# A change to a kernel

A Trainium2 kernel in raw Bass. Each change is traced through the code before it is run; then its result is given, and at the end why.

## The inputs

The reference program's inputs, by name, type and shape:

~~~text
x: float32 [32, 64, 256]
ctx_2048: float32 [32, 64, 256]
mask_BxS2_bk0: bool [32, 64]
L0_attn_Wq: float32 [256, 256]
L0_attn_bq: float32 [256]
L0_attn_Wk: float32 [256, 64]
L0_attn_bk: float32 [64]
L0_attn_Wv: float32 [256, 64]
L0_attn_bv: float32 [64]
L0_attn_Wo: float32 [256, 256]
L0_attn_bo: float32 [256]
L0_attn_alpha: float32 [16]
L0_xattn_gamma: float32 []
L0_ffn_Wr: float32 [8, 256]
L0_ffn_Wg: float32 [8, 176, 256]
L0_ffn_Wu: float32 [8, 176, 256]
L0_ffn_Wd: float32 [8, 256, 176]
L0_ffn_Wsg: float32 [352, 256]
L0_ffn_Wsu: float32 [352, 256]
L0_ffn_Wsd: float32 [256, 352]
L1_attn_W_in: float32 [1288, 256]
L1_attn_conv_w: float32 [768, 4]
L1_attn_conv_b: float32 [768]
L1_attn_dt_bias: float32 [8]
L1_attn_A_log: float32 [8]
L1_attn_D: float32 [8]
L1_attn_norm_weight: float32 [512]
L1_attn_W_out: float32 [256, 512]
L1_xattn_norm_w: float32 [256]
L1_xattn_wq: float32 [256, 256]
L1_xattn_wk: float32 [256, 256]
L1_xattn_wv: float32 [256, 256]
L1_xattn_wo: float32 [256, 256]
L1_xattn_wg: float32 [256, 256]
L1_ffn_gate_w: float32 [8, 256]
L1_ffn_w1: float32 [704, 256]
L1_ffn_w3: float32 [704, 256]
L1_ffn_w2: float32 [256, 704]
L1_ffn_a1: float32 [8, 16, 256]
L1_ffn_b1: float32 [8, 704, 16]
L1_ffn_a3: float32 [8, 16, 256]
L1_ffn_b3: float32 [8, 704, 16]
L1_ffn_a2: float32 [8, 16, 704]
L1_ffn_b2: float32 [8, 256, 16]
~~~

## The kernel

This version passes the check below. Parts that the changes do not touch are left out, as marked.

~~~python
from contextlib import ExitStack
import numpy as np
import concourse.bass as bass
from concourse import mybir
F32 = mybir.dt.float32
BF16 = mybir.dt.bfloat16
ALU = mybir.AluOpType
ACT = mybir.ActivationFunctionType
AX = mybir.AxisListType
ds = bass.ds
P = 128
B, T, D = 32, 64, 256
NTOK = B * T
TILES = NTOK // P
# ... lines 15 to 25 left out
    def __init__(self, eng, sem, per, it=0):
        self.eng, self.sem, self.per, self.it, self.n = eng, sem, per, it, 0
# ... lines 28 to 30 left out
    def wait(self, back=0):
# ... lines 32 to 65 left out
        self.live = i is not None or 0 <= c < TILES
# ... lines 67 to 79 left out
class TileNorm:
# ... lines 81 to 93 left out
    def variance_power(self, gp, x):
        gp.wait_ge(self.mv_done, x.t + 1)
        gp.sem_inc(self.k.passed, 1)
        gp.tensor_scalar(self.rstd[x.v][:], self.mv[x.v][:, 1:2], EPS, None, ALU.add).then_inc(self.eps_done, 1)
        gp.wait_ge(self.eps_done, x.t + 1)
        gp.tensor_tensor(self.rstd[x.v][:], self.rstd[x.v][:], self.k.mhalf[:, 0:1], ALU.pow).then_inc(self.rstd_done, 1)
# ... lines 100 to 132 left out
def layer0_attention(k):
    nc, io, sem = k.nc, k.io, k.sem
    k.kparts = nc.dram_tensor("kparts", (TILES, 3, 3, 8, P // 8, D), BF16, kind="Internal").ap()
    with ExitStack() as ctx:
# ... lines 137 to 143 left out
        factor, cos, sin = sb("factor", [P, H20]), sb("cos", [P, HD]), sb("sin", [P, HD])
        causal = sb("causal", [P, T], BF16)
        qk, sq = many(2, "qk", [P, H20, HD]), many(2, "sq", [P, H20, HD])
        ss, nrm, sc = many(2, "ss", [P, H20]), many(2, "nrm", [P, H20]), many(2, "sc", [P, H20])
        turned, rot, qkr = many(2, "turned", [P, H20, HD]), many(2, "rot", [P, H20, HD]), many(2, "qkr", [P, 2 * HEADS, HD])
        qT, kbd = many(2, "qT", [P, 2, P]), many(2, "kbd", [P, 4, 4, T])
        sm, mx, pr = many(2, "sm", [P, 16, T]), many(2, "mx", [P, 16]), many(2, "pr", [P, 8, P])
        pt, vbd = many(2, "pt", [P, 8, P]), many(4, "vbd", [P, 2, GROUPS, 2, HD + 1])
        rc, yn, yT = many(2, "rc", [P, 16]), many(2, "yn", [P, 16, HD]), many(2, "yT", [P, KD, P])
        c_in, c_parts = many(3, "c", [P, D]), many(3, "cparts", [P, 3, D], BF16)
        r = many(2, "r", [P, D])
        stats, mv, rstd = many(2, "stats", [P, 6]), many(2, "mv", [P, 2]), many(2, "rstd", [P, 1])
        qkv_ps, tr = k.ps("a_qkv", [P, 512], F32, ctx), k.ps("a_tr", [P, 4, P], F32, ctx)
        s_ps, pt_ps = k.ps("a_s", [P, 2, 512], F32, ctx), k.ps("a_pt", [P, 8, P], F32, ctx)
        y_ps, o_all = k.ps("a_y", [P, 512], F32, ctx), k.ps("a_o", [P, 4, P], F32, ctx)
        o_ps, o_tr = o_all[:, 0:KD, :].rearrange("p a b -> p (a b)"), o_all[:, KD:2 * KD, :]
        proj_in, const, resid_in, ctx_in = sem("a_projection_in"), sem("a_const_in"), sem("a_resid_in"), sem("a_ctxT_in")
        x_in = [sem(f"a_x_in{c}") for c in range(NCHUNK)]
        c_loaded, c_written = ([sem(f"a_{n}{v}") for v in range(3)] for n in ("context_in", "parts_written"))
        FILLS, filled = 13, sem("a_rows_filled")
        bo_full, bo_out, resid_ready = sem("a_bo_full"), sem("a_bo_out"), sem("a_resid_ready")
        qkv_full, sq_out, qk_out, v_out = sem("a_qkv_full"), sem("a_sq_out"), sem("a_qk_out"), sem("a_v_out")
        summed, rooted, normed, rot_steps, rotated = sem("a_summed"), sem("a_rooted"), sem("a_normed"), sem("a_rot_steps"), sem("a_rotated")
        qk_turned, qT_out, kbd_out = sem("a_qk_turned"), sem("a_qT_out"), sem("a_kbd_out")
        s_full, max_done, shifted, exped = sem("a_s_full"), sem("a_max_done"), sem("a_shifted"), sem("a_exped")
        pt_full, pt_out, y_full, rc_done, y_out = sem("a_pt_full"), sem("a_pt_out"), sem("a_y_full"), sem("a_rc_done"), sem("a_y_out")
        y_turned, yT_out, o_full, o_out = sem("a_y_turned"), sem("a_yT_out"), sem("a_o_full"), sem("a_o_out")
        stats_done, mv_done, eps_done, rstd_done = sem("a_stats_done"), sem("a_mv_done"), sem("a_eps_done"), sem("a_rstd_done")
        rn_done, rn_turned, rT_out = sem("a_rn_done"), sem("a_rn_turned"), sem("a_rT_out")
        vbd_zero, vbd_set, parts_steps, split = sem("a_vbd_zero"), sem("a_vbd_set"), sem("a_parts_steps"), sem("a_context_split")
# ... lines 174 to 180 stand in the diff
            @block.sync
            def _(sp):
                def chunk_in(c):
                    sp.dma_start(k.residT[:, :, c * CHUNK:(c + 1) * CHUNK], io["xT"][:, :, c * CHUNK:(c + 1) * CHUNK]).then_inc(x_in[c], 16)
                def context_in(t):
                    if t >= 3:
                        sp.wait_ge(split, t - 2)
                    sp.dma_start(c_in[t % 3][:], io["ctx_dg"][:, t, :]).then_inc(c_loaded[t % 3], 16)
                def parts_out(t):
                    sp.wait_ge(split, t + 1)
                    for j in range(3):
                        sp.dma_start(k.kparts[t, j].rearrange("i d g f -> (d g) i f"),
                                     c_parts[t % 3][:, j, :].unsqueeze(1).broadcast_to([P, 3, D])).then_inc(c_written[t % 3], 16)
                for dst, src in proj_consts:
                    sp.dma_start(dst[:], io[src]).then_inc(proj_in, 16)
                chunk_in(0)
                context_in(0)
                sp.dma_start(k.resid[:], io["x"]).then_inc(resid_in, 16)
                chunk_in(1)
                context_in(1)
                for s in range(SLOTS):
                    if live(s + 2):
                        context_in(s + 2)
                    if s in (1, 2):
                        chunk_in(s + 1)
                    if s == 3:
                        sp.dma_start(k.ctxT[:], io["ctxT"]).then_inc(ctx_in, 16)
                    if live(s - 1):
                        parts_out(s - 1)
# ... lines 210 to 219 left out
            def _(gp):
                def with_bias(t):
                    gp.tensor_tensor(k.resid[:, t, :], k.resid[:, t, :], bo_all[:], ALU.add).then_inc(resid_ready, 1)
                def variance_power(t):
                    v = t % 2
                    gp.wait_ge(mv_done, t + 1)
                    if t >= 2:
                        gp.wait_ge(rn_done, t - 1)
                    gp.tensor_scalar(rstd[v][:], mv[v][:, 1:2], EPS, None, ALU.add).then_inc(eps_done, 1)
                    gp.wait_ge(eps_done, t + 1)
                    gp.tensor_tensor(rstd[v][:], rstd[v][:], k.mhalf[:, 0:1], ALU.pow).then_inc(rstd_done, 1)
                def norms(t):
                    v = t % 2
                    gp.wait_ge(summed, t + 1)
                    gp.tensor_tensor(nrm[v][:], ss[v][:], k.phalf[:, 0:H20], ALU.pow).then_inc(rooted, 1)
                    gp.wait_ge(rooted, t + 1)
                    gp.tensor_scalar(nrm[v][:], nrm[v][:], 1e-6, None, ALU.add).then_inc(normed, 1)
                def parts(t):
                    c, p, n = c_in[t % 3], c_parts[t % 3], 4 * t
                    gp.wait_ge(c_loaded[t % 3], 16 * (t // 3 + 1))
                    if t >= 3:
                        gp.wait_ge(c_written[t % 3], 48 * (t // 3))
                    gp.tensor_copy(p[:, 0, :], c[:]).then_inc(parts_steps, 1)
                    gp.wait_ge(parts_steps, n + 1)
                    gp.tensor_tensor(c[:], c[:], p[:, 0, :], ALU.subtract).then_inc(parts_steps, 1)
                    gp.wait_ge(parts_steps, n + 2)
                    gp.tensor_copy(p[:, 1, :], c[:]).then_inc(parts_steps, 1)
                    gp.wait_ge(parts_steps, n + 3)
                    gp.tensor_tensor(c[:], c[:], p[:, 1, :], ALU.subtract).then_inc(parts_steps, 1)
                    gp.wait_ge(parts_steps, n + 4)
                    gp.tensor_copy(p[:, 2, :], c[:]).then_inc(split, 1)
                for v in range(4):
                    gp.memset(vbd[v][:], 0.0).then_inc(vbd_zero, 1)
                gp.wait_ge(vbd_zero, 4)
                for v in range(4):
# ... lines 255 to 271 stand in the diff
                    act.dma_start(dst[:], io[src]).then_inc(const, 16)
                def weights_out(t):
                    act.wait_ge(pt_full, t + 1)
                    if t >= 2:
                        act.wait_ge(y_full, t - 1)
                    act.activation(pt[t % 2][:], pt_ps[:], ACT.Copy).then_inc(pt_out, 1)
                def projected(t):
                    act.wait_ge(qkv_full, t + 1)
                    if t >= 2:
                        act.wait_ge(rotated, 2 * (t - 1))
                    flat = qkv_ps[:, 0:NQK].rearrange("p (h d) -> p h d", d=HD)
                    act.activation(sq[t % 2][:], flat, ACT.Square).then_inc(sq_out, 1)
                    act.activation(qk[t % 2][:], flat, ACT.Copy).then_inc(qk_out, 1)
                    v4 = qkv_ps[:, NQK:NQK + 2 * NV].rearrange("p (b g d) -> p b g d", b=2, g=GROUPS)
                    if t >= 4:
                        act.wait_ge(y_full, t - 3)
                    for h2 in range(2):
                        rows = slice(h2 * T, (h2 + 1) * T)
                        act.activation(vbd[t % 4][rows, :, :, h2, 0:HD], v4[rows], ACT.Copy).then_inc(v_out, 1)
                def turned_out(t):
                    act.wait_ge(rn_turned, t + 1)
                    act.activation(k.residT[:, :, t * P:(t + 1) * P], tr[:, 0:KD, :], ACT.Copy).then_inc(rT_out, 1)
                def y_turned_out(t):
                    act.wait_ge(y_turned, t + 1)
                    if t >= 2:
                        act.wait_ge(o_full, t - 1)
                    act.activation(yT[t % 2][:], o_tr, ACT.Copy).then_inc(yT_out, 1)
                def exps(t):
                    act.wait_ge(shifted, t + 1)
                    if t >= 2:
                        act.wait_ge(pt_full, t - 1)
                    act.activation(pr[t % 2][:].rearrange("p a b -> p (a b)"), sm[t % 2][:].rearrange("p a b -> p (a b)"),
                                   ACT.Exp).then_inc(exped, 1)
                def queries_keys(t):
                    act.wait_ge(qk_turned, t + 1)
                    if t >= 2:
                        act.wait_ge(s_full, t - 1)
                    act.activation(qT[t % 2][:], tr[:, 0:2, :], ACT.Copy).then_inc(qT_out, 1)
                    kT = tr[:, 2:4, :].rearrange("p h (b s) -> p (h b) s", b=2)
                    for j in range(4):
                        act.activation(kbd[t % 2][:, :, j, :], kT, ACT.Copy, scale=k.headmask[:, j:j + 1]).then_inc(kbd_out, 1)
# ... lines 313 to 318 stand in the diff
                        projected(s)
# ... lines 320 to 335 stand in the diff
                def softmax(t):
                    v = t % 2
                    s = s_ps[:].rearrange("p r (h s) -> p (r h) s", s=T)
                    dve.wait_ge(s_full, t + 1)
                    dve.tensor_reduce(mx[v][:], s, AX.X, ALU.max).then_inc(max_done, 1)
                    dve.wait_ge(max_done, t + 1)
                    if t >= 2:
                        dve.wait_ge(exped, t - 1)
                    dve.tensor_tensor(sm[v][:], s, mx[v][:].unsqueeze(2).broadcast_to([P, 16, T]), ALU.subtract).then_inc(shifted, 1)
                def squares(t):
                    dve.wait_ge(sq_out, t + 1)
                    if t >= 2:
                        dve.wait_ge(rooted, t - 1)
                    dve.tensor_reduce(ss[t % 2][:], sq[t % 2][:], AX.X, ALU.add).then_inc(summed, 1)
                def apply(t):
                    v = t % 2
                    dve.wait_ge(rstd_done, t + 1)
                    dve.tensor_scalar(k.resid[:, t, :], r[v][:], mv[v][:, 0:1], rstd[v][:], ALU.subtract, ALU.mult).then_inc(rn_done, 1)
                def rotate(t):
                    v, full, n = t % 2, [P, H20, HD], 6 * t
                    half = [slice(0, HALF), slice(HALF, HD)]
                    dve.wait_ge(qk_out, t + 1)
                    if t >= 2:
                        dve.wait_ge(qk_turned, t - 1)
                    dve.tensor_tensor(rot[v][:], qk[v][:], cos[:].unsqueeze(1).broadcast_to(full), ALU.mult).then_inc(rot_steps, 1)
                    for a in range(2):
                        dve.tensor_tensor(turned[v][:, :, half[a]], qk[v][:, :, half[1 - a]],
                                          sin[:, half[a]].unsqueeze(1).broadcast_to([P, H20, HALF]), ALU.mult).then_inc(rot_steps, 1)
                    dve.wait_ge(normed, t + 1)
                    dve.reciprocal(sc[v][:], nrm[v][:]).then_inc(rot_steps, 1)
                    dve.wait_ge(rot_steps, n + 3)
                    dve.tensor_tensor(rot[v][:], rot[v][:], turned[v][:], ALU.add).then_inc(rot_steps, 1)
                    dve.wait_ge(rot_steps, n + 4)
                    dve.tensor_tensor(sc[v][:], sc[v][:], factor[:], ALU.mult).then_inc(rot_steps, 1)
                    dve.wait_ge(rot_steps, n + 6)
                    dve.tensor_tensor(qkr[v][:, 0:HEADS, :], rot[v][:, 0:HEADS, :], sc[v][:, 0:HEADS].unsqueeze(2).broadcast_to([P, HEADS, HD]),
                                      ALU.mult).then_inc(rotated, 1)
                    dve.tensor_tensor(qkr[v][:, HEADS:2 * HEADS, :].rearrange("p (g j) d -> p g j d", j=4),
                                      rot[v][:, HEADS:H20, :].unsqueeze(2).broadcast_to([P, GROUPS, 4, HD]),
                                      sc[v][:, HEADS:H20].unsqueeze(2).unsqueeze(3).broadcast_to([P, GROUPS, 4, HD]), ALU.mult).then_inc(rotated, 1)
                def quotient(t):
                    v = t % 2
                    y = y_ps[:, 0:16 * (HD + 1)].rearrange("p (h d) -> p h d", d=HD + 1)
                    dve.wait_ge(y_full, t + 1)
                    dve.reciprocal(rc[v][:], y[:, :, HD]).then_inc(rc_done, 1)
                    dve.wait_ge(rc_done, t + 1)
                    if t >= 2:
                        dve.wait_ge(y_turned, t - 1)
                    dve.tensor_tensor(yn[v][:], y[:, :, 0:HD], rc[v][:].unsqueeze(2).broadcast_to([P, 16, HD]), ALU.mult).then_inc(y_out, 1)
                def sums(t):
                    v = t % 2
                    dve.wait_ge(o_full, t + 1)
                    dve.wait_ge(resid_ready, t + 1)
                    dve.tensor_tensor(r[v][:], o_ps, k.resid[:, t, :], ALU.add).then_inc(o_out, 1)
                    dve.wait_ge(o_out, t + 1)
                    dve.bn_stats(stats[v][:], r[v][:]).then_inc(stats_done, 1)
                    dve.wait_ge(stats_done, t + 1)
                    if t >= 2:
# ... lines 394 to 411 stand in the diff
                    if t % TPC == 0:
                        pe.wait_ge(x_in[t // TPC], 16)
                    if t >= 1:
                        pe.wait_ge(qk_out, t)
                        pe.wait_ge(v_out, 2 * t)
                    for kd in range(KD):
                        pe.matmul(qkv_ps[:, 0:NQK], k.residT[:, kd, t * P:(t + 1) * P], wqkv[:, kd, 0:NQK], start=(kd == 0), stop=False)
                    pe.matmul(qkv_ps[:, 0:NQK], k.ones[0:1, :], biasrow[0:1, 0:NQK], start=False, stop=True)
                    for b in range(2):
                        for h2 in range(2):
                            for kd in range(KD):
                                ins = pe.matmul(qkv_ps[h2 * T:(h2 + 1) * T, NQK + b * NV:NQK + (b + 1) * NV],
                                                k.residT[:, kd, t * P + b * T:t * P + (b + 1) * T], wqkv[:, kd, NQK:NQK + NV],
                                                start=(kd == 0), stop=(kd == KD - 1))
                    ins.then_inc(qkv_full, 1)
                def scores(t):
                    pe.wait_ge(kbd_out, 4 * (t + 1))
                    pe.wait_ge(qT_out, t + 1)
                    if t >= 1:
                        pe.wait_ge(shifted, t)
                    for r2 in range(2):
                        pe.matmul(s_ps[:, r2, :], k.identb[:], causal[:].unsqueeze(1).broadcast_to([P, 8, T]), start=True, stop=False)
                    for r2 in range(2):
                        rows = slice(r2 * 64, r2 * 64 + 64)
                        for hh in range(2):
                            for b in range(2):
                                ins = pe.matmul(s_ps[b * T:(b + 1) * T, r2, hh * 256:(hh + 1) * 256],
                                                qT[t % 2][rows, hh, b * T:(b + 1) * T],
                                                kbd[t % 2][rows, hh * 2 + b, :, :].rearrange("p h s -> p (h s)"),
                                                start=False, stop=(hh == 1))
                    ins.then_inc(s_full, 1)
                def weights(t):
                    pe.wait_ge(exped, t + 1)
                    if t >= 1:
                        pe.wait_ge(pt_out, t)
                    for c in range(8):
                        ins = pe.transpose(pt_ps[:, c, :], pr[t % 2][:, c, :], k.ident[:])
                    ins.then_inc(pt_full, 1)
                def mix(t):
                    pe.wait_ge(pt_out, t + 1)
                    if t >= 1:
                        pe.wait_ge(y_out, t)
                    for c in range(8):
                        g = (c // 2 % 2) * 2 + c // 4
                        for b in range(2):
                            ins = pe.matmul(y_ps[b * T:(b + 1) * T, c * 34:(c + 1) * 34], pt[t % 2][:, c, b * T:(b + 1) * T],
                                            vbd[t % 4][:, b, g, :, :].rearrange("p h d -> p (h d)"), start=True, stop=True)
# ... lines 459 to 465 stand in the diff
                        ins = pe.transpose(tr[:, kd, :], k.resid[:, t, kd * P:(kd + 1) * P], k.ident[:])
                    ins.then_inc(rn_turned, 1)
                def turn_y(t):
                    pe.wait_ge(y_out, t + 1)
                    if t >= 1:
                        pe.wait_ge(o_out, t)
                    for kd in range(KD):
                        ins = pe.transpose(o_tr[:, kd, :], yn[t % 2][:].rearrange("p h d -> p (h d)")[:, kd * P:(kd + 1) * P], k.ident[:])
                    ins.then_inc(y_turned, 1)
                def output(t):
                    pe.wait_ge(yT_out, t + 1)
                    for c in range(KD):
                        ins = pe.matmul(o_ps, yT[t % 2][:, c, :], wo[:, c, :], start=(c == 0), stop=(c == KD - 1))
                    ins.then_inc(o_full, 1)
                def turn_queries_keys(t):
# ... lines 481 to 488 stand in the diff
                pe.wait_ge(proj_in, 16 * len(proj_consts))
                for s in range(SLOTS):
                    if live(s - 3):
# ... lines 492 to 497 stand in the diff
                        pe.wait_ge(const, 16 * len(consts))
                        pe.matmul(o_ps, k.ones[0:1, :], borow[:], start=True, stop=False)
# ... lines 500 to 515 stand in the diff
    ROWS = 9 * DT
    SCALE = float(DT) ** -0.5
    STEPS = G // 2
    LAG = STEPS + 6
    HEADS_2 = G // 2
    qparts = nc.dram_tensor("qparts", (TILES, 3, DT, G, L), BF16, kind="Internal").ap()
    with ExitStack() as ctx:
        def sb(name, shape, dt=F32):
            return k.sb("b_" + name, shape, dt, ctx)
        def many(count, name, shape, dt=F32):
            return [sb(f"{name}{v}", shape, dt) for v in range(count)]
        gamma = sb("gamma", [P, 1])
        xp, rest = many(2, "xp", [P, 3, L], BF16), sb("rest", [P, L])
        qs, ks = many(3, "qs", [P, G, L], BF16), many(3, "ks", [P, G, L], BF16)
        vt = many(2, "vt", [P, KD, G, 32])
        nm, nrest, mp = many(2, "nm", [P, 2 * G]), many(2, "nrest", [P, 2 * G]), many(2, "mp", [P, 3, 2 * G], BF16)
        mt = many(2, "mt", [96, P], BF16)
        pr = many(8, "pr", [P, KD, L])
        os_ = many(2, "os", [P, 4, L])
        nd = many(3, "nd", [P, 4, L])
        stats, mv, rstd = many(2, "stats", [P, 6]), many(2, "mv", [P, 2]), many(2, "rstd", [P, 1])
        s1 = [k.ps(f"b_s1{n}", [P, 2, 2, L], F32, ctx) for n in range(2)]
        s2 = [k.ps(f"b_s2{n}", [P, KD, L], F32, ctx) for n in range(2)]
        o_ps, tr = k.ps("b_o", [P, 2, L], F32, ctx), k.ps("b_tr", [P, 4, P], F32, ctx)
        trb = tr[:, 0, :].bitcast(BF16)[:, 0:P]
        const, preset, vt_set, gp_steps = sem("b_const_in"), sem("b_preset"), sem("b_vt_set"), sem("b_gp_steps")
        split, vt_done = sem("b_split"), sem("b_vt_done")
        written = [sem(f"b_q_written{v}") for v in range(2)]
        placed = [[sem(f"b_qk_placed{v}{h}") for h in range(2)] for v in range(3)]
        s1_full, s1_out, m_split, m_steps = sem("b_s1_full"), sem("b_s1_out"), sem("b_m_split"), sem("b_m_steps")
# ... lines 546 to 552 left out
        rn_turned, rT_out = sem("b_rn_turned"), sem("b_rT_out")
# ... lines 554 to 556 left out
        def live(t):
            return 0 <= t < TILES
        with nc.Block() as block:
# ... lines 560 to 615 left out
            def _(gp):
                def parts(t):
                    x, xs, n = xp[t % 2], k.resid[:, t, :], 4 * t
                    if t >= 2:
                        gp.wait_ge(written[t % 2], 48 * (t // 2))
                    gp.tensor_copy(x[:, 0, :], xs).then_inc(gp_steps, 1)
                    gp.wait_ge(gp_steps, n + 1)
                    gp.tensor_tensor(rest[:], xs, x[:, 0, :], ALU.subtract).then_inc(gp_steps, 1)
                    gp.wait_ge(gp_steps, n + 2)
                    gp.tensor_copy(x[:, 1, :], rest[:]).then_inc(gp_steps, 1)
                    gp.wait_ge(gp_steps, n + 3)
                    gp.tensor_tensor(rest[:], rest[:], x[:, 1, :], ALU.subtract).then_inc(gp_steps, 1)
                    gp.wait_ge(gp_steps, n + 4)
                    gp.tensor_copy(x[:, 2, :], rest[:]).then_inc(split, 1)
# ... lines 630 to 636 left out
                def sums(t):
                    x = nd[t % 3]
                    gp.wait_ge(rec_done, t + 1)
                    gp.tensor_tensor(x[:, 0, :], x[:, 0, :], x[:, 1, :], ALU.mult).then_inc(quot_done, 1)
                    gp.wait_ge(quot_done, t + 1)
                    gp.tensor_tensor(x[:, 2, :], x[:, 0, :], k.resid[:, t, :], ALU.add).then_inc(r_done, 1)
# ... lines 643 to 650 left out
                parts(0)
                parts(1)
# ... lines 653 to 656 left out
                for s in range(TILES + 4):
                    if live(s + 2):
                        parts(s + 2)
                    if live(s - 1):
                        values(s - 1)
                    if live(s - 3):
                        sums(s - 3)
# ... lines 664 to 708 left out
            def _(act):
                def exps(x, g):
                    act.wait_ge(s2_full, G * x + g + 1)
                    if g % 4 == 0 and 4 * x + g // 4 >= 2:
                        act.wait_ge(pv_done, 4 * x + g // 4 - 1)
                    act.activation(pr[g % 8][:], s2[g % 2][:], ACT.Exp, scale=SCALE).then_inc(s2_out, 1)
# ... lines 715 to 724 left out
                def turned_out(t):
                    act.wait_ge(rn_turned, t + 1)
                    act.activation(k.residT[:, :, t * P:(t + 1) * P], tr[:, 0:KD, :], ACT.Copy).then_inc(rT_out, 1)
                for step in range(LAST):
# ... lines 729 to 732 left out
                    if live(x):
                        exps(x, 2 * j)
# ... lines 735 to 738 left out
                    if live(x):
                        exps(x, 2 * j + 1)
                    if n == TURN_AT and live(s - 4):
                        turned_out(s - 4)
            @block.tensor
            def _(pe):
# ... lines 745 to 755 left out
                def turn_maxima(t):
                    pe.wait_ge(m_split, t + 1)
                    if live(t - 4):
                        pe.wait_ge(rT_out, t - 3)
# ... lines 760 to 784 left out
                def turn(t):
                    pe.wait_ge(rn_done, t + 1)
                    pe.wait_ge(mt_out, min(t + 4, TILES))
                    if t >= 1:
                        pe.wait_ge(rT_out, t)
# ... lines 790 to 806 left out
class ChunkNorm:
# ... lines 808 to 827 left out
    def variance_power(self, gp, c, u):
        gp.wait_ge(self.mv_done, c + 1)
        gp.sem_inc(self.k.passed, 1)
        gp.tensor_scalar(self.rstd[u][:], self.mv[u][:, :, 1], EPS, None, ALU.add).then_inc(self.eps_done, 1)
        gp.wait_ge(self.eps_done, c + 1)
        gp.tensor_tensor(self.rstd[u][:], self.rstd[u][:], self.k.mhalf[:, 0:TPC], ALU.pow).then_inc(self.rstd_done, 1)
# ... lines 834 to 853 left out
def choose_two(dve, st, logits, best, cand, top, masks, maxima, descending):
    E = logits.shape[-1]
# ... lines 856 to 872 left out
def three_parts(dve, st, parts, value):
    for j in range(3):
        st.wait()
        st.done(dve.tensor_copy(parts[j], value))
        if j < 2:
            st.wait()
            st.done(dve.tensor_tensor(value, value, parts[j], ALU.subtract))
# ... lines 880 to 892 left out
def layer0_experts(k, w):
    nc, io, sem = k.nc, k.io, k.sem
    E, F = NE, EF
# ... lines 896 to 898 left out
    with ExitStack() as ctx:
# ... lines 900 to 905 left out
        before, steps16, slot_no = tables[:, 0:64].rearrange("p (e f) -> p e f", e=E), tables[:, 64:80], tables[:, 80:120]
# ... lines 907 to 911 left out
        both, run = sb("both", [P, TILES, E], BF16), many(2, "run", [P, TILES, E])
# ... lines 913 to 948 left out
        rn_done, rn_turned, rT_out = sem("c_rn_done"), sem("c_rn_turned"), sem("c_rT_out")
        def live(s):
            return 0 <= s < XSLOTS
        with nc.Block() as block:
# ... lines 953 to 974 left out
            def _(gp):
# ... lines 976 to 983 left out
                def variance_power(c):
                    u = c % 2
                    gp.wait_ge(mv_done, TPC * (c + 1))
                    gp.tensor_scalar(rstd[u][:], mv[u][:, :, 1], EPS, None, ALU.add).then_inc(eps_done, 1)
                    gp.wait_ge(eps_done, c + 1)
                    gp.tensor_tensor(rstd[u][:], rstd[u][:], k.mhalf[:, 0:TPC], ALU.pow).then_inc(rstd_done, 1)
                    gp.wait_ge(rstd_done, c + 1)
                    gp.tensor_tensor(shift[u][:], mv[u][:, :, 0], rstd[u][:], ALU.mult).then_inc(product_done, 1)
                    gp.wait_ge(product_done, c + 1)
                    gp.tensor_scalar(shift[u][:], shift[u][:], -1.0, None, ALU.mult).then_inc(shift_done, 1)
# ... lines 994 to 1002 left out
                for c in range(NCHUNK):
                    variance_power(c)
            @block.scalar
            def _(act):
# ... lines 1007 to 1017 left out
                def turned_out(t):
                    act.wait_ge(rn_turned, t + 1)
                    act.activation(k.residT[:, :, t * P:(t + 1) * P], xt_ps[t % 2], ACT.Copy).then_inc(rT_out, 1)
# ... lines 1021 to 1051 left out
                for t in range(TILES):
                    apply(t)
                    if t >= 1:
                        turned_out(t - 1)
                turned_out(TILES - 1)
# ... lines 1057 to 1178 left out
            def _(pe):
# ... lines 1180 to 1235 left out
                def turn_back(t):
                    pe.wait_ge(rn_done, t + 1)
                    if t >= 2:
                        pe.wait_ge(rT_out, t - 1)
                    for kd in range(KD):
                        ins = pe.transpose(xt_ps[t % 2][:, kd, :], k.resid[:, t, kd * P:(kd + 1) * P], k.ident[:])
                    ins.then_inc(rn_turned, 1)
# ... lines 1243 to 1280 left out
                for t in range(TILES):
                    turn_back(t)
def layer1_state_space(k):
# ... lines 1284 to 1287 left out
    SLOTS = TILES + 7
# ... lines 1289 to 1299 left out
    for s in range(-1, SLOTS):
# ... lines 1301 to 1305 left out
    with ExitStack() as ctx:
# ... lines 1307 to 1342 left out
        def live(q):
            return 0 <= q < TILES
        with nc.Block() as block:
# ... lines 1346 to 1355 left out
            def _(gp):
# ... lines 1357 to 1372 left out
                def variance_power(q):
                    v = q % 4
                    gp.wait_ge(mv_done, q + 1)
                    if q >= 4:
                        gp.wait_ge(rn_done, q - 3)
                    gp.tensor_scalar(rstd[v][:], mv[v][:, 1:2], EPS, None, ALU.add).then_inc(eps_done, 1)
                    gp.wait_ge(eps_done, q + 1)
                    gp.tensor_tensor(rstd[v][:], rstd[v][:], k.mhalf[:, 0:1], ALU.pow).then_inc(rstd_done, 1)
                    gp.wait_ge(rstd_done, q + 1)
                    gp.tensor_tensor(shift[v][:], mv[v][:, 0:1], rstd[v][:], ALU.mult).then_inc(product_done, 1)
                    gp.wait_ge(product_done, q + 1)
                    gp.tensor_scalar(shift[v][:], shift[v][:], -1.0, None, ALU.mult).then_inc(shift_done, 1)
# ... lines 1385 to 1393 left out
                for s in range(SLOTS):
# ... lines 1395 to 1398 left out
                    if live(s - 3):
                        variance_power(s - 3)
            @block.scalar
            def _(act):
# ... lines 1403 to 1466 left out
                for s in range(SLOTS):
# ... lines 1468 to 1480 left out
            def _(dve):
# ... lines 1482 to 1570 left out
                for s in range(SLOTS):
# ... lines 1572 to 1587 left out
            def _(pe):
# ... lines 1589 to 1672 left out
                for s in range(SLOTS):
# ... lines 1674 to 1705 left out
def layer1_cross_attention(k, w):
# ... lines 1707 to 1709 left out
    with ExitStack() as ctx:
# ... lines 1711 to 1727 left out
        vbd_zero, vbd_set = sem("e_vbd_zero"), sem("e_vbd_set")
        qk_full, qT_out, kbd_out = sem("e_qk_full"), sem("e_qT_out"), sem("e_kbd_out")
# ... lines 1730 to 1735 left out
        rstd_done, rn_done, rn_turned, rT_out = sem("e_rstd_done"), sem("e_rn_done"), sem("e_rn_turned"), sem("e_rT_out")
        SLOTS = TILES + 6
        def live(t):
            return 0 <= t < TILES
        with nc.Block() as block:
            @block.gpsimd
            def _(gp):
# ... lines 1743 to 1747 left out
                def variance_power(t):
                    v = t % 2
                    gp.wait_ge(mv_done, t + 1)
                    if t >= 2:
                        gp.wait_ge(rn_done, t - 1)
                    gp.tensor_scalar(rstd[v][:], mv[v][:, 1:2], EPS, None, ALU.add).then_inc(eps_done, 1)
                    gp.wait_ge(eps_done, t + 1)
                    gp.tensor_tensor(rstd[v][:], rstd[v][:], k.mhalf[:, 0:1], ALU.pow).then_inc(rstd_done, 1)
# ... lines 1756 to 1759 left out
                for v in range(4):
                    for h2 in range(2):
                        gp.memset(vbd[v][h2 * T:(h2 + 1) * T, :, :, h2, HD:], 1.0).then_inc(vbd_set, 1)
                gp.wait_ge(vbd_set, 8)
                for s in range(SLOTS):
                    if live(s - 5):
                        variance_power(s - 5)
# ... lines 1767 to 1769 left out
            def _(act):
# ... lines 1771 to 1774 left out
                def turned_out(t):
                    act.wait_ge(rn_turned, t + 1)
                    act.activation(k.residT[:, :, t * P:(t + 1) * P], pt_ps[:, 0:KD, :], ACT.Copy).then_inc(rT_out, 1)
                def exps(t):
                    act.wait_ge(shifted, t + 1)
                    act.wait_ge(fac_done, t + 1)
                    if t >= 2:
                        act.wait_ge(pt_full, t - 1)
                    act.activation(pr[t % 2][:].rearrange("p a b -> p (a b)"), sm[t % 2][:].rearrange("p a b -> p (a b)"),
                                   ACT.Exp, scale=fac[:, t:t + 1]).then_inc(exped, 1)
                def queries_keys_out(t):
# ... lines 1786 to 1790 left out
                    for j in range(4):
                        act.activation(kbd[t % 2][:, :, j, :], kT, ACT.Copy, scale=k.headmask[:, j:j + 1]).then_inc(kbd_out, 1)
# ... lines 1793 to 1797 left out
                def y_turned_out(t):
                    act.wait_ge(y_turned, t + 1)
                    if t >= 2:
                        act.wait_ge(o_full, t - 1)
                    act.activation(yT[t % 2][:], o_tr, ACT.Copy).then_inc(yT_out, 1)
# ... lines 1803 to 1815 left out
                for s in range(SLOTS):
                    if live(s - 6):
                        turned_out(s - 6)
                    if live(s - 2):
                        exps(s - 2)
# ... lines 1821 to 1824 left out
                    if live(s - 4):
                        y_turned_out(s - 4)
                    if live(s + 1):
                        square(s + 1)
                    if live(s):
                        if s == 0:
                            act.wait_ge(vbd_set, 8)
                        values_gate_out(s)
            @block.vector
            def _(dve):
# ... lines 1835 to 1850 left out
                def quotient(t):
                    v = t % 2
                    y = y_ps[:, 0:16 * (HD + 1)].rearrange("p (h d) -> p h d", d=HD + 1)
                    dve.wait_ge(y_full, t + 1)
                    dve.tensor_scalar(total[v][:], y[:, :, HD], TINY, None, ALU.max).then_inc(total_done, 1)
                    dve.wait_ge(total_done, t + 1)
                    dve.reciprocal(total[v][:], total[v][:]).then_inc(rc_done, 1)
                    dve.wait_ge(rc_done, t + 1)
                    if t >= 2:
                        dve.wait_ge(y_turned, t - 1)
                    dve.tensor_tensor(yn[v][:], y[:, :, 0:HD], total[v][:].unsqueeze(2).broadcast_to([P, 16, HD]), ALU.mult).then_inc(y_out, 1)
                def sums(t):
                    v = t % 2
                    dve.wait_ge(o_full, t + 1)
                    dve.wait_ge(vg_out, 3 * (t + 1))
                    if t >= 2:
                        dve.wait_ge(rn_done, t - 1)
                    dve.scalar_tensor_tensor(r[v][:], gate[t % 6][:], 1.0, o_ps, ALU.add, ALU.mult).then_inc(o_out, 1)
                    dve.wait_ge(o_out, t + 1)
                    dve.tensor_tensor(r[v][:], r[v][:], k.resid[:, t, :], ALU.add).then_inc(r_done, 1)
                    dve.wait_ge(r_done, t + 1)
                    dve.bn_stats(stats[v][:], r[v][:]).then_inc(stats_done, 1)
                    dve.wait_ge(stats_done, t + 1)
                    if t >= 2:
                        dve.wait_ge(rstd_done, t - 1)
                    dve.bn_aggr(mv[v][:], stats[v][:]).then_inc(mv_done, 1)
# ... lines 1877 to 1882 left out
                for s in range(SLOTS):
# ... lines 1884 to 1887 left out
                    if live(s - 3):
                        quotient(s - 3)
                    if live(s - 4):
                        sums(s - 4)
            @block.tensor
            def _(pe):
                def queries_keys(t):
                    cols = slice(t * P, (t + 1) * P)
                    if t >= 1:
                        pe.wait_ge(kbd_out, 4 * t)
# ... lines 1898 to 1913 left out
                def scores(t):
                    pe.wait_ge(kbd_out, 4 * (t + 1))
# ... lines 1916 to 1929 left out
                def weights(t):
# ... lines 1931 to 1933 left out
                    if t >= 4:
                        pe.wait_ge(rT_out, t - 3)
# ... lines 1936 to 1961 left out
                def turn_back(t):
                    pe.wait_ge(rn_done, t + 1)
                    pe.wait_ge(pt_out, min(t + 4, TILES))
                    if t >= 1:
                        pe.wait_ge(rT_out, t)
                    for kd in range(KD):
                        ins = pe.transpose(pt_ps[:, kd, :], k.resid[:, t, kd * P:(kd + 1) * P], k.ident[:])
                    ins.then_inc(rn_turned, 1)
                pe.wait_ge(pre_done, 2 * KD + 2)
                for s in range(SLOTS):
# ... lines 1972 to 1985 left out
                    if live(s - 5):
                        turn_back(s - 5)
def layer1_experts(k, w):
    nc, io, sem = k.nc, k.io, k.sem
    E, F = 8, 704
# ... lines 1991 to 1994 left out
    with ExitStack() as ctx:
# ... lines 1996 to 2047 left out
        with nc.Block() as block:
# ... lines 2049 to 2057 left out
            def _(gp):
                def variance_power(q):
                    v = q % 4
                    gp.wait_ge(mv_done, q + 1)
                    gp.tensor_scalar(rstd[v][:], mv[v][:, 1:2], EPS, None, ALU.add).then_inc(eps_done, 1)
                    gp.wait_ge(eps_done, q + 1)
                    gp.tensor_tensor(rstd[v][:], rstd[v][:], k.mhalf[:, 0:1], ALU.pow).then_inc(rstd_done, 1)
                for g in range(STEPS + 1):
                    c, m = divmod(g, HT)
                    if m >= 3 and c >= 1:
                        variance_power(TPC * (c - 1) + m - 3)
                    if m == 0 and c >= 2:
                        variance_power(TPC * (c - 2) + 3)
                for t in range(TPC):
                    variance_power(TPC * (NCHUNK - 1) + t)
# ... lines 2073 to 2130 left out
            def _(dve):
# ... lines 2132 to 2178 left out
                def sums(q, bank):
                    v = q % 4
                    dve.wait_ge(o_full, q + 1)
                    dve.tensor_tensor(r[v][:], bank[:, 0:D], k.resid[:, q, :], ALU.add).then_inc(r_done, 1)
                    dve.wait_ge(r_done, q + 1)
                    dve.bn_stats(stats[v][:], r[v][:]).then_inc(stats_done, 1)
                    dve.wait_ge(stats_done, q + 1)
                    dve.bn_aggr(mv[v][:], stats[v][:]).then_inc(mv_done, 1)
# ... lines 2187 to 2207 left out
                parts = pieces[:, :, 2 * E:].rearrange("p t (n j) -> p t n j", n=2)
                three_parts(dve, st, [parts[:, :, :, j] for j in range(3)], wk[:])
# ... lines 2210 to 2215 left out
                for g in range(STEPS + 1):
# ... lines 2217 to 2222 left out
                    if q >= 0:
                        sums(q, o_ps[q % 2])
# ... lines 2225 to 2242 left out
                for t in range(TPC):
                    sums(first + t, tail[t])
# ... lines 2245 to 2389 left out
def experts_layout(f, out, rows_to_parts):
# ... lines 2391 to 2394 left out
    E, F, FS = NE, EF, SHARED
# ... lines 2396 to 2426 left out
    same = row[:, None] // T == row[None, :] // T
# ... lines 2428 to 2441 left out
def lora_layout(f, out, rows_to_parts):
    E, R, F = 8, 16, 704
# ... lines 2444 to 2524 left out
~~~

## The check

Each version is built for the chip and then run in the instruction-level simulator with its race detector on. The run must end, and the outputs must be finite and agree with the reference within bounds. A version can fail by a data race, a semaphore race, a deadlock, NaN or inf, wrong values, a read of memory that it has not written, or a refusal by the build. The simulator fills memory that was never written with NaN and refuses most reads of bytes that still belong to an earlier tile.

## Change 1, to the kernel above

~~~diff
--- before.py
+++ after.py
@@ -174,7 +174,7 @@
         proj_consts = ((wqkv, "a_wqkv"), (biasrow, "a_bias"))
         consts = ((factor, "a_factor"), (cos, "cos"), (sin, "sin"), (k.headmask, "headmask"), (causal, "a_mask"),
                   (wo, "a_wo"), (borow, "a_bo"), (bvcol, "a_bvcol"))
-        SLOTS = TILES + 6
+        SLOTS = TILES + 7
         def live(t):
             return 0 <= t < TILES
         with nc.Block() as block:
@@ -255,17 +255,19 @@
                     for h2 in range(2):
                         gp.memset(vbd[v][h2 * T:(h2 + 1) * T, :, :, h2, HD:], 1.0).then_inc(vbd_set, 1)
                 for s in range(SLOTS):
-                    if live(s - 5):
-                        variance_power(s - 5)
+                    if live(s):
+                        if s == 0:
+                            gp.wait_ge(vbd_set, 8)
+                        parts(s)
                     if live(s - 3):
                         if s == 3:
                             gp.wait_ge(resid_in, 16)
                             gp.wait_ge(bo_out, 1)
                         with_bias(s - 3)
+                    if live(s - 5):
+                        variance_power(s - 5)
                     if live(s):
                         norms(s)
-                    if live(s):
-                        parts(s)
             @block.scalar
             def _(act):
                 for dst, src in consts:
@@ -313,6 +315,8 @@
                 for s in range(SLOTS):
                     if live(s - 3):
                         weights_out(s - 3)
+                    if live(s - 6):
+                        turned_out(s - 6)
                     if live(s):
                         if s == 0:
                             act.wait_ge(vbd_set, 8)
@@ -320,16 +324,14 @@
                     if s == 2:
                         act.wait_ge(bo_full, 1)
                         act.activation(bo_all[:], o_ps, ACT.Copy).then_inc(bo_out, 1)
-                    if live(s - 2):
-                        exps(s - 2)
-                    if live(s - 4):
-                        y_turned_out(s - 4)
-                    if live(s - 5):
-                        turned_out(s - 5)
                     if live(s - 1):
                         if s == 1:
                             act.wait_ge(const, 16 * len(consts))
                         queries_keys(s - 1)
+                    if live(s - 4):
+                        y_turned_out(s - 4)
+                    if live(s - 2):
+                        exps(s - 2)
             @block.vector
             def _(dve):
                 dve.wait_ge(const, 16 * len(consts))
@@ -394,18 +396,18 @@
                         dve.wait_ge(rstd_done, t - 1)
                     dve.bn_aggr(mv[v][:], stats[v][:]).then_inc(mv_done, 1)
                 for s in range(SLOTS):
+                    if live(s - 1):
+                        rotate(s - 1)
+                    if live(s - 5):
+                        sums(s - 5)
                     if live(s - 2):
                         softmax(s - 2)
                     if live(s):
                         squares(s)
+                    if live(s - 3):
+                        quotient(s - 3)
                     if live(s - 5):
                         apply(s - 5)
-                    if live(s - 1):
-                        rotate(s - 1)
-                    if live(s - 3):
-                        quotient(s - 3)
-                    if live(s - 4):
-                        sums(s - 4)
             @block.tensor
             def _(pe):
                 def project(t):
@@ -459,7 +461,7 @@
                     ins.then_inc(y_full, 1)
                 def turn_back(t):
                     pe.wait_ge(rn_done, t + 1)
-                    pe.wait_ge(kbd_out, min(4 * (t + 4), 4 * TILES))
+                    pe.wait_ge(kbd_out, min(4 * (t + 5), 4 * TILES))
                     if t >= 1:
                         pe.wait_ge(rT_out, t)
                     for kd in range(KD):
@@ -481,8 +483,8 @@
                     pe.wait_ge(rotated, 2 * (t + 1))
                     if t >= 1:
                         pe.wait_ge(kbd_out, 4 * t)
-                    if t >= 4:
-                        pe.wait_ge(rT_out, t - 3)
+                    if t >= 5:
+                        pe.wait_ge(rT_out, t - 4)
                     for c in range(4):
                         ins = pe.transpose(tr[:, c, :], qkr[t % 2][:, 8 * c:8 * c + 8, :].rearrange("p h d -> p (h d)"), k.ident[:])
                     ins.then_inc(qk_turned, 1)
@@ -492,6 +494,8 @@
                         weights(s - 3)
                     if live(s - 2):
                         scores(s - 2)
+                    if live(s - 6):
+                        turn_back(s - 6)
                     if live(s):
                         project(s)
                     if s == 1:
@@ -500,16 +504,14 @@
                         for c in range(KD):
                             ins = pe.matmul(o_ps, bvcol[:, c:c + 1].broadcast_to([P, P]), wo[:, c, :], start=False, stop=(c == KD - 1))
                         ins.then_inc(bo_full, 1)
+                    if live(s - 1):
+                        turn_queries_keys(s - 1)
                     if live(s - 4):
                         turn_y(s - 4)
                     if live(s - 3):
                         mix(s - 3)
-                    if live(s - 5):
-                        turn_back(s - 5)
                     if live(s - 4):
                         output(s - 4)
-                    if live(s - 1):
-                        turn_queries_keys(s - 1)
 def layer0_cross_attention(k):
     nc, io, sem = k.nc, k.io, k.sem
     G, DT, L = P // 8, 8, D
~~~

### Trace

1. Hunks in the diff's order.
- `SLOTS` goes from `TILES + 6` to `TILES + 7`, 22 to 23 trips with `TILES` = 16.
- GpSimd order becomes `parts(s)`, `with_bias(s-3)`, `variance_power(s-5)`, `norms(s)`, with a `vbd_set >= 8` wait at s = 0. It touches `c_in`, `c_parts`, `resid`, `rstd`, `nrm`.
- ACT order becomes `weights_out(s-3)`, `turned_out(s-6)`, `projected(s)`, the bias copy, `queries_keys(s-1)`, `y_turned_out(s-4)`, `exps(s-2)`. `turned_out` moves one slot later.
- DVE order becomes `rotate(s-1)`, `sums(s-5)`, `softmax(s-2)`, `squares(s)`, `quotient(s-3)`, `apply(s-5)`. `sums` moves one slot later.
- `turn_back` waits on `kbd_out` for t + 5 tiles, and `turn_queries_keys` on `rT_out` for t - 4, from t = 5. Both concern the bank `tr`.
- PE order becomes `weights(s-3)`, `scores(s-2)`, `turn_back(s-6)`, `project(s)`, the bias group, `turn_queries_keys(s-1)`, `turn_y(s-4)`, `mix(s-3)`, `output(s-4)`.

2. Slot range. The latest stage is `turn_back(s-6)`/`turned_out(s-6)`; tile 15 falls at s = 21, inside 0..22. At s = 22 every offset from 0 to 6 gives a tile of at least 16, so `live` is false throughout. No tile is dropped.

3. `tr`, first question: can `turn_back(t)` overwrite query/key columns that ACT still reads? At slot s, t = s - 6 and PE has issued turns up to tile s - 2. The wait is `4 * (t + 5)` = 4(s - 1), which the fourth `kbd` copy of tile s - 2 reaches. At s = 6: t = 0, value 20, tiles 0..4, exactly those turned. At s = 12: t = 6, value 44, tiles 0..10. At s = 17: t = 11, value 64. At s = 21: t = 15, the `min` gives 64. All the query and key reads of `tr` up to there sit before that increment on ACT, whose queue the Trainium skill (PSUM page) calls strict FIFO.

4. `tr`, opposite direction. `turn_queries_keys(t)` at slot t + 1 follows `turn_back(t - 5)`. Its wait `rT_out >= t - 4` counts tiles 0..t - 5. For t = 5, s = 6: value 1, after `turn_back(0)`. For t = 15, s = 16: value 11, after `turn_back(10)`. For t = 4 no turn back has run, so the guard `t >= 5` fits. From s = 17 only `turn_back` writes, and `rT_out >= t` separates those. The bank is always handed over by a full wait.

5. Does the handover cycle? At s = 6 PE issues `turn_back(0)`: `rn_done >= 1` comes from `apply(0)` in DVE slot 5, and `kbd_out >= 20` from ACT slot 5. PE then runs `project(6)` and waits in `turn_queries_keys(5)` for `rT_out >= 1`. ACT in slot 6 runs `weights_out(3)`, fed by `weights(3)` already issued, then `turned_out(0)`. Its copy precedes `queries_keys(5)`, so that wait is met without a cycle.

6. The rest of PE slot s. `weights(s-3)` needs `exped` from ACT slot s - 1, now that slot's last job, which itself needs only `softmax(s-3)` from DVE slot s - 1. `scores(s-2)` needs `kbd_out` and `shifted` from slot s - 1. `project(s)` needs `qk_out`, `v_out` from slot s - 1. `turn_queries_keys(s-1)` needs `rotated >= 2s`, the first DVE job of slot s. `turn_y(s-4)` needs `o_out >= s - 4`, that is `sums(s-5)`, second on DVE. `mix(s-3)` needs `pt_out`, first on ACT. `output(s-4)` needs `yT_out`, after `queries_keys(s-1)` on ACT, whose turn PE issued earlier. None waits on a later PE job.

7. DVE slot s. `rotate(s-1)` needs `qk_out >= s` and `normed >= s` from slot s - 1. `sums(s-5)` needs `o_full >= s - 4`, from `output(s-5)` in PE slot s - 1, and `resid_ready >= s - 4`, given in GpSimd slot s - 2. `softmax(s-2)` follows `scores(s-2)`, `squares(s)` follows `projected(s)`, `quotient(s-3)` follows `mix(s-3)`. `mix(s-3)` needs `pt_out` and the DVE's previous `quotient`. `apply(s-5)` needs `variance_power(s-5)`, which GpSimd reaches before `norms(s)` and which `sums(s-5)` feeds. GpSimd's `norms(s)` needs `squares(s)`, ahead of `apply` on DVE. No cycle appears there.

8. GpSimd and SP. `parts(s)` waits for `context_in(s)`, issued by SP in slot s - 2 or the prologue, and for `c_written` from `parts_out(s-3)` in SP slot s - 2. For t = 3 the value is 48, three DMAs of 16. `context_in(t)` for t = 3 needs `split >= 1`, from `parts(0)`. The new wait `vbd_set >= 8` is met by 4 × 2 own memsets. With `bo_out` at s = 3: ACT copies at s = 2 after `projected(2)`, and PE's bias group at s = 1 precedes `project(2)`. That also closes.

9. Does the later `sums` upset the o bank? `o_ps` and `o_tr` share one 2 KiB bank. `output(s-5)` fills it, `sums(s-5)` reads it on DVE in slot s, and `turn_y(s-4)` waits `o_out >= t`, the same count. Then ACT reads `o_tr`, and `output` waits `yT_out >= t + 1`. The first `turn_y(0)` at s = 4 needs `y_out >= 1`, which descends from `pt_out` on ACT in slot 3, behind the bias copy of slot 2. PE, ACT and DVE never hold this bank together. In `output` both matmuls are adjacent with `start=(c == 0)`, so no other flag clear splits the group.

10. Two-deep buffers under the new order.
- `r`, `mv`: `sums(t)` in slot t + 5 waits `o_full >= t + 1` from `output(t)`, which follows `turn_back(t-2)` on PE in slot t + 4 and so its wait `rn_done >= t - 1`, raised by `apply(t-2)`. GpSimd's read of `mv` is closed by `rstd_done >= t - 1`, and `rstd` reuse by `rn_done >= t - 1`.
- `sq`: `projected(t)` waits `rotated >= 2 * (t - 1)`. `rotate(t-2)` runs in DVE slot t - 1, after `squares(t-2)` of slot t - 2, so that read is covered too; `qk` is covered directly.
- `nrm`: `norms(t)` needs `squares(t)`, which is behind `rotate(t-2)` and even `rotate(t-1)` on DVE.
- `sm`, `pr`, `qT`, `kbd`, `yn`, `yT`, `pt` are guarded by `exped`, `pt_full`, `s_full`, `y_turned`, `o_full` and `y_full` counts for t - 2. `vbd` is four deep, with `y_full >= t - 3`.

11. Same-engine reads after writes: the Trainium skill (VectorE page) says the DRAIN does not make these safe. `sums` waits on `o_out` and `stats_done` internally; `apply` follows `rstd_done`, which descends from `mv_done`. `rotate` keeps its `rot_steps` waits, n + 3, n + 4 and n + 6. Reordering whole functions leaves each wait inside its function.

12. `residT` and `resid`. `turned_out(t)` writes its tile in slot t + 6, after `rn_turned`, which PE raises long after `project(t)` read it. `apply(t)` writes `resid` after `sums(t)` read it, through `mv_done` and `rstd_done`; `turn_back` waits `rn_done`. Constants: `queries_keys(0)` still meets the `const` wait at s = 1, and DVE waits `const` at its top.

13. Neighbours on PE: `scores` ends on row groups at 64 in `s_ps`, and `turn_back` then writes `tr`, a different bank. No two row tiles newly meet in one bank. Semaphores keep one producing engine each, with unchanged counts.

14. Forecast. The riskiest access is `turn_back(t)` writing `tr` while queries and keys are copied out; `pe.wait_ge(kbd_out, min(4 * (t + 5), 4 * TILES))` matches the new issue order exactly, and `rT_out >= t - 4` matches the return. No fault was found on the printed lines, so a pass is expected.

Verdict before the run: it passes the check (chance of passing: 93 in 100).

### Result

The version passed the check. It also gave the right result on a Trainium2 chip.

## Why change 1 passed

A near version failed with a data race:

~~~text
RaceCondition: Serialization hazard (Pool instruction with Q7 core 0 writing SBUF partitions 64-79 then Pool instruction with Q7 core 4 writing SBUF partitions 64-79): the earlier instruction is Pool instruction #25 and engine Pool is only synchronized with Pool instructions through #17 when the current instruction issues; two Q7 cores both reading, or both writing, the same 16 SBUF partitions at the same time can corrupt data and hang the Pool engine (seen on trn2 hardware). Make the Pool engine wait for the earlier instruction's completion before it issues the current one.
Earlier instruction:
[cut]
~~~

From that version to this one:

~~~diff
--- before.py
+++ after.py
@@ -257,4 +257,6 @@
                 for s in range(SLOTS):
                     if live(s):
+                        if s == 0:
+                            gp.wait_ge(vbd_set, 8)
                         parts(s)
                     if live(s - 3):
@@ -314,4 +316,6 @@
                     if live(s - 3):
                         weights_out(s - 3)
+                    if live(s - 6):
+                        turned_out(s - 6)
                     if live(s):
                         if s == 0:
@@ -329,6 +333,4 @@
                     if live(s - 2):
                         exps(s - 2)
-                    if live(s - 6):
-                        turned_out(s - 6)
             @block.vector
             def _(dve):
@@ -493,4 +495,6 @@
                     if live(s - 2):
                         scores(s - 2)
+                    if live(s - 6):
+                        turn_back(s - 6)
                     if live(s):
                         project(s)
@@ -501,6 +505,4 @@
                             ins = pe.matmul(o_ps, bvcol[:, c:c + 1].broadcast_to([P, P]), wo[:, c, :], start=False, stop=(c == KD - 1))
                         ins.then_inc(bo_full, 1)
-                    if live(s - 6):
-                        turn_back(s - 6)
                     if live(s - 1):
                         turn_queries_keys(s - 1)
~~~

The place most open to breaking is GpSimd's first job. The setup ends with `gp.memset(vbd[v][h2 * T:(h2 + 1) * T, :, :, h2, HD:], 1.0)`; for `h2 = 1` the operand starts at partition 64, so Q7 core 0 writes 64-79. `parts(0)` then copies over all 128 partitions, where core 4 writes 64-79.

The rule comes from the message: two cores must not both write the same 16 partitions at once. The Trainium skill's GPSIMD page adds that consecutive Pool instructions are no barrier between cores.

In the kernel before the change, `norms(0)` was the first live Pool job. Its `gp.wait_ge(summed, t + 1)` follows `squares(0)`, then ACT's `projected(0)`, which comes after `act.wait_ge(vbd_set, 8)`. So the memsets were complete by a roundabout path.

The change puts `parts(0)` first. Its only early wait, `c_loaded`, counts a DMA and says nothing of the memsets. The near version lacked `gp.wait_ge(vbd_set, 8)`, and Pool was synchronised only through #17 when #25 was still open. The message gives no code lines; #25 is likely one of the `h2 = 1` memsets and the later instruction `parts(0)`'s first copy. Eight memsets each add 1, so the wait at 8 covers all of them. The `tr` handover also closes: `kbd_out` at `4 * (t + 5)` matches tiles turned through t + 4.

The trace in hindsight. The forecast was right, but the trace ranked the `tr` bank as riskiest and passed over what the new wait protects. Step 8 took `gp.wait_ge(vbd_set, 8)` only as a possible deadlock; its count of 4 × 2 is right, yet the memsets against `parts(0)` were never compared.

Step 6 is false in "which itself needs only `softmax(s-3)`": `exps` also waits `pt_full >= t - 1` from t = 2, met by `weights(t - 2)`, so no cycle follows.

The counts in steps 3 and 4 recompute correctly: 20, 44, 64 and 1, 11. Step 11 tested same-engine order only on DVE, leaving Pool untested. The pass settles the doubts over `tr` and the slot order in the simulator.

To carry over. When a reorder makes a full-partition Pool instruction the first after Pool memsets that start at partition 64, check that Pool itself waits for those memsets, since the old order may have supplied that wait through another engine.
